# A change to a kernel

A Trainium2 kernel in raw Bass. Each change is traced through the code before it is run; then its result is given, and at the end why.

## The inputs

From the reference program:

~~~python
kernel_name = 'mk_gnn_resnorm_d4_gnn_r16_9bc49c'
~~~

The reference program's inputs, by name, type and shape:

~~~text
x: float32 [3125, 128]
src: int32 [50000]
dst: int32 [50000]
edge_attr_128: float32 [50000, 128]
edge_weight: float32 [50000]
L0_gnn_W1: float32 [128, 128]
L0_gnn_b1: float32 [128]
L0_gnn_W2: float32 [128, 128]
L0_gnn_b2: float32 [128]
L0_gnn_W3: float32 [128, 128]
L0_gnn_b3: float32 [128]
L1_gnn_weight_l: float32 [128, 128]
L1_gnn_weight_r: float32 [128, 128]
L1_gnn_att: float32 [1, 4, 32]
L1_gnn_bias: float32 [128]
L2_gnn_W_f: float32 [384, 128]
L2_gnn_b_f: float32 [128]
L2_gnn_W_s: float32 [384, 128]
L2_gnn_b_s: float32 [128]
L3_gnn_conv_W: float32 [10, 128, 128]
L3_gnn_conv_b: float32 [10, 128]
L3_gnn_ln_g: float32 [10, 128]
L3_gnn_ln_b: float32 [10, 128]
L3_gnn_res_W: float32 [128, 128]
L3_gnn_res_b: float32 [128]
L3_gnn_res_g: float32 [128]
L3_gnn_res_beta: float32 [128]
~~~

## The kernel

This version passes the check below. Parts that the changes do not touch are left out, as marked.

~~~python
import numpy as np
import concourse.bass as bass
from concourse import mybir
F32 = mybir.dt.float32
I32 = mybir.dt.int32
BF16 = mybir.dt.bfloat16
F32R = mybir.dt.float32r
ALU = mybir.AluOpType
ACT = mybir.ActivationFunctionType
AX = mybir.AxisListType
N = 3125
E = 50000
# ... lines 13 to 96 left out
        before = c["h_t"][0:ER, 2 * EC:3 * EC].bitcast(I32)
# ... lines 98 to 603 left out
KP = NU + NS - 1
KP += -KP % 32
NPB = KP // PQ
# ... lines 607 to 620 left out
        self.after = sb("pairs_up_to_tile", [NS - 1, 1])
# ... lines 622 to 1368 left out
def attention(nc, c, d, att, rows, acc, meanwhile):
    from contextlib import ExitStack
    with ExitStack() as ctx:
# ... lines 1372 to 1425 left out
        LATE, AHEAD = NPB + 2 - BEHIND, 2
# ... lines 1427 to 1429 left out
        def _(pool):
            for b in range(NPB):
# ... lines 1432 to 1436 left out
            for b in range(NPB - HOLD, NPB):
# ... lines 1438 to 1443 left out
        def _(sp):
            with nc.allow_non_contiguous_dma(reason="one value to a partition"):
                sp.dma_start(att_c[:, :], att.rearrange("o h f -> (h f) o")).then_inc(s_in, 16)
            for b in range(NPB):
# ... lines 1448 to 1460 left out
            for b in range(NPB - 4, NPB):
# ... lines 1462 to 1465 left out
        def _(pe):
# ... lines 1467 to 1531 left out
            for i in range(NPB + BEHIND + 1):
# ... lines 1533 to 1536 left out
                if 2 <= i <= NPB + 1:
# ... lines 1538 to 1544 left out
                if 1 <= i < NPB:
                    keep_busy(i - 1)
                if i < NPB:
                    terms(i)
        @block.scalar
        def _(act):
# ... lines 1551 to 1601 left out
            for i in range(NPB + BEHIND):
# ... lines 1603 to 1608 left out
                if 1 <= i <= NPB:
# ... lines 1610 to 1614 left out
                if 0 <= i - BEHIND + AHEAD < NPB:
# ... lines 1616 to 1618 left out
        def _(dve):
# ... lines 1620 to 1692 left out
            def merge(b):
                tile = four(nc, dve, c["pair_tile"], b, NS - 1)
                s = b // PER_SB
                dve.wait_ge(s_A, b + 1)
                carries = b % PER_SB == 0 and b
                if carries:
                    dve.wait_ge(s_sl, s + 1)
                    dve.wait_ge(s_O, PQ * b)
                    for w in range(2):
                        heads = acc[:, w, bass.ds(tile[0], 1), :].rearrange("r o (h f) -> r (o h) f", h=HEADS)
                        vec.tensor_tensor(heads, heads, scale[:, :].unsqueeze(2).to_broadcast([T, HEADS, HW]), ALU.mult).then_inc(s_rs, 1)
                for q in range(PQ):
                    k = b * PQ + q
                    dve.wait_ge(s_O, k - 1) if k >= 2 else dve.wait_ge(s_cl, 1)
                    if carries and q < 2:
                        dve.wait_ge(s_rs, 2 * s)
                    o = acc[:, q % 2, bass.ds(tile[q], 1), :].rearrange("r o f -> r (o f)")
                    vec.tensor_tensor(o, o, sums(b)[0:T, q // 2, (q % 2) * SW:(q % 2 + 1) * SW], ALU.add).then_inc(s_O, 1)
            onehots_t(0)
            for i in range(NPB + BEHIND + 1):
                if BEHIND <= i < NPB + BEHIND:
                    message(i - BEHIND)
                if 1 <= i <= NPB:
# ... lines 1716 to 1720 left out
                if i + 1 < NPB:
# ... lines 1722 to 1726 left out
                if i > BEHIND:
                    merge(i - BEHIND - 1)
# ... lines 1729 to 1745 left out
def bridge_and_gate(nc, c, d, br, acc, rows, ea, w_f, w_s, ly, room):
    from contextlib import ExitStack
    with ExitStack() as ctx:
# ... lines 1749 to 1792 left out
        names = ("weights_loaded", "weights_negated", "sums_cleared", "onehot", "onehot_t", "edge_t", "edge_t_copied",
                 "core_sum", "core_sum_read", "core_abs", "core_exp", "log", "softplus", "gate", "messages", "pair_sums", "node_sums", "columns_summed",
# ... lines 1795 to 1809 left out
        def _(pool):
# ... lines 1811 to 1814 left out
            for b in range(NPB):
# ... lines 1816 to 1820 left out
            for b in range(NPB - 4, NPB):
                pool.wait_ge(s_g[b % 4], 16 * PQ * (b // 4 + 1))
        @block.sync
        def _(sp):
# ... lines 1825 to 1841 left out
            for b in range(4, NPB):
# ... lines 1843 to 1846 left out
            for b in range(NPB - 4, NPB):
# ... lines 1848 to 1850 left out
        def _(pe):
# ... lines 1852 to 1938 left out
            for b in range(NPB):
                if b + 2 < NPB:
                    transposes(b + 2)
                if b + 1 < NPB:
# ... lines 1943 to 1945 left out
            scatter(NPB - 1)
        @block.scalar
        def _(act):
# ... lines 1949 to 1992 left out
            for b in range(NPB):
# ... lines 1994 to 1997 left out
                if b + 2 < NPB:
# ... lines 1999 to 2005 left out
            gate(NPB - 1)
        @block.vector
        def _(dve):
# ... lines 2009 to 2046 left out
                dve.wait_ge(s_p1, g + 1)
                vec.tensor_tensor(rows[:, 2, s0:s0 + n, :], full[:, g % 3, 0:n, :], rows[:, 1, s0:s0 + n, :], ALU.subtract).then_inc(s_p2, 1)
            def copy_places(b):
                n = min(3, NPB - b) * PQ
                if b:
                    dve.wait_ge(s_oh, b)
                vec.tensor_copy(places[:, 0:n], c["pair_dst"][:, b * PQ:b * PQ + n]).then_inc(s_pl, 1)
            def onehots(b):
                dve.wait_ge(s_dr[b % 4], 16 * (b // 4 + 1))
                if b >= 2:
                    dve.wait_ge(s_z, b - 1)
                vec.tensor_scalar(oht[:, b % 2, :], dr[0:T, b % 4, :], c["lane"][0:T, 0:1], None, ALU.is_equal).then_inc(s_oht, 1)
                if b >= 4:
                    dve.wait_ge(s_A, b - 3)
                dve.wait_ge(s_pl, b // 3 + 1)
                place = places[:, b % 3 * PQ:(b % 3 + 1) * PQ]
                vec.tensor_tensor(oh[:, b % 4, :, :], c["ramp"][:, 0:T].unsqueeze(1).to_broadcast([128, PQ, T]),
                                  place.unsqueeze(2).to_broadcast([128, PQ, T]), ALU.is_equal).then_inc(s_oh, 1)
            def add(b):
                dve.wait_ge(s_z, b + 1)
                dve.wait_ge(s_g[b % 4], 16 * PQ * (b // 4 + 1))
                if b >= 2:
                    dve.wait_ge(s_sp, b - 1)
                vec.tensor_tensor(z[:, b % 2, :, :], core_of(b), xj[:, b % 4, :, :], ALU.add).then_inc(s_zr, 1)
            def softplus(b):
                dve.wait_ge(s_ln, b + 1)
                if b >= 1:
                    dve.wait_ge(s_msg, b)
                vec.scalar_tensor_tensor(sp_[:, :, :], z[:, b % 2, :, :], 0.0, core_of(b), ALU.max, ALU.add).then_inc(s_sp, 1)
            def message(b):
                dve.wait_ge(s_gt, b + 1)
                dve.wait_ge(s_oh, b + 1)
                if b >= 2:
                    dve.wait_ge(s_A, b - 1)
                vec.tensor_tensor(msg[:, b % 2, :, :], gate_of(b), sp_[:, :, D:W], ALU.mult).then_inc(s_msg, 1)
            def merge(b):
                node = four(nc, dve, c["pair_node"], b, N - T)
                dve.wait_ge(s_A, b + 1)
                for q in range(PQ):
                    k = b * PQ + q
                    dve.wait_ge(s_O, k - 1) if k >= 2 else dve.wait_ge(s_cl, 1)
                    o = (odd if q % 2 else c["h_t"])[:, bass.ds(node[q], T)]
                    vec.tensor_tensor(o, o, p_a[:, q * T:(q + 1) * T], ALU.add).then_inc(s_O, 1)
            def fold(b):
                for j, (c0, n) in enumerate(SPANS):
                    if DONE[j] == b:
                        dve.wait_ge(s_O, PQ * (b + 1))
                        cols = slice(c0, c0 + n)
                        vec.tensor_tensor(c["h_t"][:, cols], c["h_t"][:, cols], odd[:, cols], ALU.add).then_inc(s_fin, 1)
                        dve.wait_ge(s_fin, j + 1)
            normed(0)
            normed(1)
            for i in range(NG_ + 3):
                if there(i):
                    added(i)
                if there(i + 2):
                    normed(i + 2)
                if i == 0:
                    dve.wait_ge(br.s_w, br.LOADS)
                    vec.tensor_scalar(br.w[:, :, 0:D], br.w[:, :, 0:D], -1.0, None, ALU.mult).then_inc(br.s_n, 1)
                    vec.tensor_scalar(br.bias[:, 0:D], br.bias[:, 0:D], -1.0, None, ALU.mult).then_inc(br.s_n, 1)
                if i == 3:
                    dve.wait_ge(br.s_n, 2)
                if there(i - 3):
                    biased(i - 3)
                if there(i - 1):
                    scaled(i - 1)
                if i == 3:
                    dve.wait_ge(s_w, 32)
                    vec.tensor_scalar(we[:, 0:D], we[:, 0:D], -1.0, None, ALU.mult).then_inc(s_wn, 1)
                if i == 7:
                    copy_places(0)
                if i in (7, 8):
                    onehots(i - 7)
            for g in range(NG_ + 1):
                if there(g):
                    rest(g)
                if there(g - 1):
                    third_part(g - 1)
            add(0)
# ... lines 2127 to 2146 stand in the diff
            fold(NPB - 1)
def graph_network(nc, a, out):
    from contextlib import ExitStack
    c = shared_tensors(nc)
    c["sems"].begin(c)
    d = dram_scratch(nc)
    c["adj_stored"] = [c["sems"].take(f"adjacency_columns_stored_{k}") for k in range(2)]
    c["dinv_loaded"], c["dinv_stored"] = c["sems"].take("dinv_loaded"), c["sems"].take("dinv_stored")
    L = a["L3_gnn_conv_W"].shape[0]
    deep = {n: [a["L3_gnn_" + n][l] for l in range(L)] for n in ("conv_W", "conv_b", "ln_g", "ln_b")}
    layers, middle = ExitStack(), ExitStack()
    lz = Layers(nc, c, layers, "deep", deep["conv_W"] + [a["L3_gnn_res_W"]], [deep["conv_b"] + [a["L3_gnn_res_b"]], deep["ln_g"] + [a["L3_gnn_res_g"]],
                                                                              deep["ln_b"] + [a["L3_gnn_res_beta"]]], True)
    near = middle.enter_context(nc.sbuf_tensor("near_room", [128, PARTS * NS * D // 2], F32))
    rows = near[0:T, :].bitcast(BF16).rearrange("r (p s f) -> r p s f", p=PARTS, s=NS)
    with ExitStack() as held:
        sb, _ = scope(nc, held)
        columns = sb("adjacency_columns", [128, 2, NS, BW])
        c["dinv_rows"] = sb("dinv_rows", [NS, T])
        ly = Layers(nc, c, held, "gcn", [a[f"L0_gnn_W{i}"] for i in (1, 2, 3)], [[a[f"L0_gnn_b{i}"] for i in (1, 2, 3)]], False, columns)
        with ExitStack() as ctx:
            sb, _ = scope(nc, ctx)
            c["degree_parts"] = sb("degree_parts", [NS, NSP * BW])
            c["lane_words"] = sb("lane_words", [128, 4, 128 * GC])
            c["extra_bounds"] = sb("extra_bounds", [1, NSP + 1], I32)
            c["extra_cells"] = sb("extra_cells", [128, UO])
            c["extra_column"] = sb("extra_column", [1, UO], I32)
            c["extra_first"] = sb("extra_first", [1, UO], I32)
            c["extra_edge_step"] = sb("extra_edge_step", [128, GC])
            c["group_begun"] = sb("group_begun", [128, GC, UO])
            c["group_steps"] = sb("group_steps", [128, GC, 128])
            edge_lanes(nc, c, d, a["src"], a["dst"], a["edge_weight"], a["x"], columns)
            build_adjacency(nc, c, d, columns, ly)
        path = EdgePath(nc, c, d, held, a["src"], a["dst"], near)
        norm = NormTail(nc, c, held, "norm0", c["x_t"], path.work)
        gcn_layers(nc, c, d, ly, norm, path=path, tables=TablesTail(nc, c, d, held, norm, (a["L1_gnn_weight_l"], a["L1_gnn_weight_r"]), rows, near, path))
    c["sems"].end()
    wf, ws = a["L2_gnn_W_f"], a["L2_gnn_W_s"]
    with middle:
        sb, _ = scope(nc, middle)
        wide = sb("wide_room", [128, 2 * NS * HEADS * (HF + 1)])
        acc = wide[0:T, :].rearrange("r (w s f) -> r w s f", w=2, s=NS)
        br = Bridge(nc, c, middle)
        attention(nc, c, d, a["L1_gnn_att"], rows, acc,
                  lambda sp: br.load(sp, nc, wf, ws, a["L2_gnn_b_f"], a["L2_gnn_b_s"], a["L1_gnn_bias"]))
        target = sb("gate_target_rows", [T, PARTS, NS, 2 * D], BF16)
        lz.take_weights()
        bridge_and_gate(nc, c, d, br, acc, target, a["edge_attr_128"], wf, ws, lz, (near, wide))
    c["sems"].end()
    with layers as ctx:
        lz.make_ring(nc, ctx)
        branch = Residual(nc, c, ctx, L)
        gcn_layers(nc, c, d, lz, None, branch=branch, nodes=NodesNorm(nc, c, ctx, branch.sum, out), head=NormHead(nc, c, "norm2"))
_INS = ['x', 'src', 'dst', 'edge_attr_128', 'edge_weight', 'L0_gnn_W1', 'L0_gnn_b1', 'L0_gnn_W2', 'L0_gnn_b2', 'L0_gnn_W3', 'L0_gnn_b3',
        'L1_gnn_weight_l', 'L1_gnn_weight_r', 'L1_gnn_att', 'L1_gnn_bias', 'L2_gnn_W_f', 'L2_gnn_b_f', 'L2_gnn_W_s', 'L2_gnn_b_s',
        'L3_gnn_conv_W', 'L3_gnn_conv_b', 'L3_gnn_ln_g', 'L3_gnn_ln_b', 'L3_gnn_res_W', 'L3_gnn_res_b', 'L3_gnn_res_g', 'L3_gnn_res_beta']
def kernel(**inputs):
    import numpy as _np
    import concourse.bacc as _bacc
    from concourse import mybir as _mybir
    from concourse.bass_utils import run_bass_kernel_spmd as _run
    nc = _bacc.Bacc("TRN2", target_bir_lowering=False, num_devices=1)
    arrays, args = {}, {}
    for name in _INS:
        a = _np.ascontiguousarray(inputs[name])
        if name == 'edge_attr_128':
            rows = _np.zeros((E + EB, D), a.dtype)
            rows[:E] = a
            a = rows
        arrays[f"in_{name}_dram"] = a
        args[name] = nc.dram_tensor(f"in_{name}_dram", a.shape, _mybir.dt.from_np(a.dtype), kind="ExternalInput").ap()
    out = nc.dram_tensor("out_dram", (N, D), F32, kind="ExternalOutput").ap()
    graph_network(nc, args, out)
    r = _run(nc, [arrays], core_ids=[0])
    return r.results[0]["out_dram"]
~~~

## The check

Each version is built for the chip and then run in the instruction-level simulator with its race detector on. The run must end, and the outputs must be finite and agree with the reference within bounds. A version can fail by a data race, a semaphore race, a deadlock, NaN or inf, wrong values, a read of memory that it has not written, or a refusal by the build. The simulator fills memory that was never written with NaN and refuses most reads of bytes that still belong to an earlier tile.

## Change 1, to the kernel above

~~~diff
--- before.py
+++ after.py
@@ -2127,20 +2127,19 @@
             for b in range(NPB):
                 if b >= 1:
                     softplus(b - 1)
+                if b >= 2:
+                    merge(b - 2)
+                    fold(b - 2)
+                if b % 3 == 1 and 3 < b + 2 < NPB:
+                    copy_places(b + 2)
                 if b + 2 < NPB:
                     onehots(b + 2)
                 if b >= 1:
                     message(b - 1)
                 if b + 1 < NPB:
                     add(b + 1)
-                else:
-                    softplus(b)
-                if b >= 1:
-                    merge(b - 1)
-                if 1 <= b < NPB - 1:
-                    fold(b - 1)
-                if b % 3 == 0 and b + 3 < NPB:
-                    copy_places(b + 3)
+            softplus(NPB - 1)
+            merge(NPB - 2)
             message(NPB - 1)
             fold(NPB - 2)
             merge(NPB - 1)
~~~

### Trace

1. The diff has one hunk, in the Vector engine's main loop of `bridge_and_gate`.
   - Added after `softplus(b - 1)`: `merge(b - 2)` and `fold(b - 2)` for `b >= 2`. They touch `p_a` in PSUM, `c["h_t"]`, `odd`, `c["pair_node"]`, and the semaphores s_A, s_O, s_cl, s_fin.
   - Added before `onehots(b + 2)`: `copy_places(b + 2)` under `b % 3 == 1 and 3 < b + 2 < NPB`. It touches `places`, s_oh, s_pl.
   - Removed: the `else: softplus(b)`, the in-loop `merge(b - 1)` and `fold(b - 1)`, and `copy_places(b + 3)` under `b % 3 == 0 and b + 3 < NPB`.
   - Added after the loop: `softplus(NPB - 1)` and `merge(NPB - 2)`, before `message(NPB - 1)`, `fold(NPB - 2)`, `merge(NPB - 1)`.

2. Call counts of `merge`. Before, the loop ran merge(0) at b=1 up to merge(NPB-2) at b=NPB-1, and merge(NPB-1) came after it. Now merge(0) runs at b=2, merge(NPB-3) at b=NPB-1, then merge(NPB-2) and merge(NPB-1) follow the loop. Each index occurs once and in rising order, so s_O still rises by PQ per block.

3. Call counts of `fold`. Before, `1 <= b < NPB - 1` gave fold(0) to fold(NPB-3). Now b=2 to NPB-1 gives the same fold(0) to fold(NPB-3). fold(NPB-2) and fold(NPB-1) remain after the loop. Each fold still comes after the merge of its own block. Its line `dve.wait_ge(s_O, PQ * (b + 1))` therefore asks only for increments from merges already issued: for fold(0), merge(0) gives PQ. No self-wait arises there.

4. Call counts of `softplus`. Iteration b=NPB-1 issues softplus(NPB-2), and the tail issues softplus(NPB-1). Before, the last one sat in the `else`. For softplus(NPB-1), `dve.wait_ge(s_msg, b)` needs NPB-1 messages, namely message(0) to message(NPB-2). message(NPB-2) is issued inside iteration NPB-1, ahead of it. That closes.

5. Does the later merge starve a wait on the Vector queue? Take b=4.
   - onehots(6) waits `dve.wait_ge(s_A, b - 3)` with its own b=6, so s_A >= 3, that is scatter(2). Its input is message(2), issued in iteration 3.
   - merge(2) itself waits s_A >= 3 and now stands just before onehots(6).
   - If scatter(2) must wait for `p_a` to be read, that read is merge(1), issued at b=3. It is already past.
   - message(3) waits s_A >= 2, which is weaker.
   
   The PE bodies are left out, so the exact scatter wait cannot be read. On the printed lines no cycle shows in this part.

6. `copy_places`. The body ends with `.then_inc(s_pl, 1)` and copies up to three blocks of `pair_dst` into `places`. The consumer is `onehots(b)`, with `dve.wait_ge(s_pl, b // 3 + 1)`. Blocks 0 to 2 need s_pl >= 1, blocks 3 to 5 need 2, blocks 6 to 8 need 3. So there must be one copy at 0, 3, 6 and so on, each issued before the first onehots of its group.

7. The trips of the old placement: at b=0, `b % 3 == 0` gives copy_places(3) at the end of the iteration, after onehots(2). At b=1, onehots(3) waits s_pl >= 2, which copies 0 and 3 supply. At b=3, copy_places(6) comes before onehots(6) at b=4.

8. The trips of the new placement:
   - b=0: `0 % 3 == 1` is false, so no copy. onehots(2) waits s_pl >= 1, met by `copy_places(0)` at `i == 7`.
   - b=1: `1 % 3 == 1` is true, and b + 2 = 3. The second test is `3 < 3 < NPB`, and `3 < 3` is false. No copy.
   - b=4: b + 2 = 6, `3 < 6 < NPB` holds if NPB > 6, and copy_places(6) would be issued.
   
   The intended copy of group 3 is therefore skipped.

9. Is copy_places(3) issued somewhere else? Before the main loop the Vector program calls only `copy_places(0)`, with `onehots(i - 7)` for i = 7 and 8, giving onehots(0) and onehots(1). Then come the `rest`/`third_part` loop and `add(0)`, and the diffed lines start right after. Inside the loop the only call is the one in step 8. The tail after it has none. The semaphore s_pl is incremented in `copy_places` only, among the printed lines, and the copied data is consumed on the same engine, so no other engine has a visible part in it.

10. Is onehots(3) reached? It needs `b + 2 < NPB` at b=1, so NPB > 3. `KP += -KP % 32` makes KP a positive multiple of 32, and `NPB = KP // PQ`. The names `four(...)` and the indexing `sums(b)[0:T, q // 2, (q % 2) * SW:...]` point to PQ = 4, which gives NPB >= 8. The loops `range(NPB - 4, NPB)` with indices `b % 4` also assume at least four blocks. So onehots(3) is issued.

11. The Vector queue at b=1, in order:
    - softplus(0) waits s_ln >= 1 and runs; its placement is unchanged.
    - The `b >= 2` branch is skipped.
    - onehots(3) waits `s_dr[3]` >= 16 and s_z >= 2, then writes `oht[:, 1]` and increments s_oht.
    - It skips the s_A wait, because 3 < 4.
    - It reaches `dve.wait_ge(s_pl, 2)` with s_pl at 1.
    
    Everything that could raise s_pl, the first being copy_places(6) at b=4, lies behind this wait in the same in-order stream. The wait can never pass.

12. What the rest does then: message(0) comes after onehots(3) in iteration 1, so s_msg stays at 0. Scatter of block 0 has no message, and s_A cannot reach 1 from valid work. The other engines come to a stop behind s_msg and s_zr. Nothing outside the Vector stream can release it.

13. Could another fault come first? Up to this point the stream differs from the old one only by the missing copy_places(3) and by merge(0), which is not yet reached. At b=0 the old order had onehots(2), add(1), copy_places(3), and the new one has the first two. No access has moved ahead of a guard. The stale-places read that the missing copy would otherwise cause is held off by the very s_pl wait that hangs.

14. Weighing. The merge, fold and softplus moves keep their counts and show no printed fault. The strict `3 <` in the copy condition drops the copy for blocks 3 to 5, and s_pl stays at 1 against a wait for 2 on the only engine that raises it. This is certain on every schedule and comes in the second trip. The forecast is a hang.

Verdict before the run: it deadlocks (chance of passing: 2 in 100).

### Result

The version deadlocked.

~~~text
DeadlockException: Deadlock detected!
simulate(): machine quiescent with 22 timeline(s) still parked — deadlock:
  Core 0: DVE waits for an instruction of its own.
  The program has branches, so an instruction said to be still to come may never run.
  Core 0: DVE is stuck at I-47065 (TensorTensor, kernel.py:2063): gate_places_copied (Sem207) is 1 and must be >= 2. DVE I-47212 (TensorCopy, kernel.py:2053) would add 1, but comes 57 instructions after this wait, on the same engine; 32 more instructions would add to it.
  Core 0: SP is stuck at I-30642 (DMACopy, kernel.py:1829): gate_onehot_t (Sem193) is 4 and must be >= 5. DVE I-47112 (TensorScalarPtr, kernel.py:2058) would add 1, but comes 18 instructions after I-47065, where DVE is stuck; 99 more instructions would add to it.
  Core 0: PL is stuck at I-29101 (RegisterMove, just before kernel.py:1819): gate_core_sum_read (Sem197) is 2 and must be >= 3. DVE I-47072 (TensorTensor, kernel.py:2070) would add 1, but comes 4 instructions after I-47065, w
~~~

## Trying a fix

Steps 8 and 11 found this: the DVE wait at I-47065, `gate_places_copied` 1 against 2, is onehots(3)'s s_pl wait, and I-47212 is the too-late copy_places(6). The strict `3 <` drops b = 1; the repair must issue copy_places(3) before onehots(3).

~~~diff
--- before.py
+++ after.py
@@ -2131,5 +2131,5 @@
                     merge(b - 2)
                     fold(b - 2)
-                if b % 3 == 1 and 3 < b + 2 < NPB:
+                if b % 3 == 1 and 3 <= b + 2 < NPB:
                     copy_places(b + 2)
                 if b + 2 < NPB:
~~~

At b = 1 copy_places(3) waits for s_oh >= 3, which onehots(0) to onehots(2), all issued earlier, supply. It raises s_pl to 2 just before onehots(3). At b = 4 copy_places(6) likewise needs six finished onehots, already issued, so no group overwrites places still being read. The remaining risk is the merge moved one iteration later: scatter in the left-out PE lines likely waits on it, but merge(b - 2) still precedes message(b - 1). A pass is likely. Chance of passing: 93 in 100.

The patched version passed the check.

The run confirms that the deadlock is gone and that the moved calls pass with the mended guard; the patched version was not run on a chip. The patch cures the fault: the missing `copy_places(3)` now supplies both data and count. It gives up no part of the change. The forecast's word on scatter guessed at left-out lines, marked likely. The printed code shows no second place to mend.

## Why change 1 failed

The deciding rule comes from the code: in one in-order stream, a wait whose count only later instructions of that stream can supply never passes. Before the change, trip b = 0 ended with `copy_places(3)`, ahead of `onehots(3)`. A chip would hang too, since the Trainium skill's page "Debugging Trainium Hangs" lists unsatisfiable semaphore waits as a cause and its PSUM page calls the Vector queue strict FIFO. That is not run.

The trace in hindsight. Steps 6 to 8 decided it, and step 11 placed the stall exactly. Step 10 took PQ = 4 from indexing, and the PQ definition is left out. The message's counts for `gate_onehot_t`, 4 done and 100 still to come, give NPB = 104, so `NPB >= 8` holds. Step 5 left the scatter's own waits open because the PE bodies are not printed. The patched version keeps the moved merges, folds and softplus, which settles that doubt for the simulator. Step 12's spread to other engines is confirmed for SP and PL: PL stands at s_zr as the step says, while SP stands at s_oht, which its list of s_msg and s_zr leaves out.

To carry over. When a periodic refill moves to another loop trip with a new guard, list the indices it now issues and compare them with every index the consumer's semaphore count requires, starting with the first refill after the prologue.
